# A change to a kernel

A Trainium2 kernel in raw Bass. Each change is traced through the code before it is run; then its result is given, and at the end why.

## The inputs

From the reference program:

~~~python
kernel_name = 'mk_decoder_postln_d1_seqx_r8_d06e15'
~~~

The reference program's inputs, by name, type and shape:

~~~text
x: float32 [4, 512, 128]
ctx_1024: float32 [4, 154, 128]
L0_attn_wq: float32 [128, 1024]
L0_attn_wk_down: float32 [128, 64]
L0_attn_wv_down: float32 [128, 64]
L0_attn_wk_up: float32 [32, 128]
L0_attn_wv_up: float32 [32, 128]
L0_attn_wo: float32 [1024, 128]
L0_xattn_ln_m_g: float32 [128]
L0_xattn_ln_m_b: float32 [128]
L0_xattn_ln_l_g: float32 [128]
L0_xattn_ln_l_b: float32 [128]
L0_xattn_Wq: float32 [128, 1024]
L0_xattn_Wkv: float32 [128, 2048]
L0_xattn_Wout: float32 [1024, 128]
L0_ffn_w_g: float32 [128, 8]
L0_ffn_c_fc: float32 [8, 128, 512]
L0_ffn_c_proj: float32 [8, 512, 128]
~~~

## The kernel

This version passes the check below. Parts that the changes do not touch are left out, as marked.

~~~python
from contextlib import ExitStack
import concourse.bass as bass
from concourse import mybir
ALU = mybir.AluOpType
ACT = mybir.ActivationFunctionType
AX_X = mybir.AxisListType.X
F32 = mybir.dt.float32
F32R = mybir.dt.float32r
BF16 = mybir.dt.bfloat16
U32 = mybir.dt.uint32
I32 = mybir.dt.int32
P = 128
B = 4
T = 512
D = 128
NT = T // P
TILES = B * NT
EPS = 1e-5
VOUTS = 3
HS, KVS, REP, DL = 8, 2, 4, 32
SELF_SCALE = float(D) ** -0.5
SHIFT_ROW = 3 * DL
# ... lines 23 to 26 left out
HX, DH = 16, 64
CROSS_SCALE = float(DH) ** -0.5
CTX = 154
CTX_TAIL = CTX - P
KEYS = T + CTX
KEYS_E = KEYS + 2
HALF = KEYS_E // 2
KC = (KEYS + P - 1) // P
KPAD = KC * P
TAIL = KEYS - (KC - 1) * P
PAIRS = HX // 2
STEPS = B * PAIRS
E, FF = 8, 512
FC = FF // P
CAP = 640
SLOTS = E * CAP
ST = CAP // P
SETUP_STORES = E + B + 4
DROPPED = 8192.0
# ... lines 46 to 48 left out
def norm_steps(tiles):
    return 2 * tiles + 11
class Names:
    def __init__(self, names, ring):
        self.names = names
        self.at = {n: k for k, n in enumerate(names)}
# ... lines 55 to 58 left out
    def before(self, name):
        k = self.at[name]
        if k >= self.ring:
            return self.names[k - self.ring], False
        return self.names[max(x for x in range(self.n) if x % self.ring == k)], True
def f(ap):
    return ap.bitcast(F32)
class Mem:
    def __init__(self, nc, ctx):
        self.nc, self.ctx = nc, ctx
    def sb(self, name, shape, dt=F32):
        return self.ctx.enter_context(self.nc.sbuf_tensor(name, shape, dt))
    def pb(self, name, shape):
        return self.ctx.enter_context(self.nc.psum_tensor(name, shape, F32))
    def sem(self, name):
        return self.ctx.enter_context(self.nc.semaphore(name))
    def split(self, name, shape):
        return self.sb(name + "_hi", shape, F32R), self.sb(name + "_lo", shape, F32R)
def setup_stage(nc, I, C):
    with ExitStack() as ctx:
# ... lines 79 to 93 left out
        loaded = m.sem("loaded")
        loaded_self = m.sem("loaded_self")
        consts = m.sem("consts")
        turned = m.sem("turned")
# ... lines 98 to 101 left out
        block = ctx.enter_context(nc.Block())
        @block.sync
        def _(sp):
            sp.dma_start(wq[:], I["wq"]).then_inc(loaded_self, 16)
            sp.dma_start(wku[:], I["wk_up"]).then_inc(loaded_self, 16)
            sp.dma_start(wvu[:], I["wv_up"]).then_inc(loaded_self, 16)
            sp.dma_start(wo[:], I["wo"].rearrange("(h p) n -> p h n", p=P)).then_inc(loaded_self, 16)
            sp.dma_start(wkd[:], I["wk_down"]).then_inc(loaded_self, 16)
            sp.dma_start(C["wvd"][:], I["wv_down"]).then_inc(loaded_self, 16)
# ... lines 111 to 120 stand in the diff
                sp.dma_start(C["xslots"][e * CAP:(e + 1) * CAP, :].rearrange("(n p) d -> p n d", p=P),
                             zero[:, 0:ST, :]).then_inc(stored, 16)
            for b in range(B):
                sp.dma_start(C["vals"][b, :, TAIL:P, KC - 1, :].rearrange("s p c -> p s c"),
                             zero[0:P - TAIL, 0:PAIRS, :]).then_inc(stored, 16)
            sp.wait_ge(high, 2)
            sp.wait_ge(low, 2)
            for part, src in enumerate((stage_hi, stage_lo)):
                for kind in range(2):
                    sp.dma_start(f(C["wpair"][:, :, part, kind, :]).rearrange("s p c -> p s c"),
# ... lines 131 to 147 stand in the diff
                               pattern=[[-1, P]], channel_multiplier=1).then_inc(consts, 1)
            pool.affine_select(out=C["maskT"][:], in_=C["maskT"][:], compare_op=ALU.is_ge, fill=MASKED, base=0,
# ... lines 150 to 160 stand in the diff
                if h % 4 == 3:
                    t.then_inc(turned, 1)
            pe.transpose(pu[:, 0, :], wku[:], C["ident"][0:DL, 0:DL])
            pe.transpose(pu[:, 1, :], wvu[:], C["ident"][0:DL, 0:DL]).then_inc(turned, 1)
# ... lines 165 to 173 left out
        def _(dve):
            for k in range(2):
                dve.wait_ge(turned, k + 1)
                dve.tensor_copy(wqT[:, 4 * k:4 * k + 4, :], pq[k][:]).then_inc(copied, 1)
            dve.wait_ge(turned, 3)
            dve.tensor_copy(upT[:], pu[:]).then_inc(copied, 1)
            dve.wait_ge(loaded, 16 * 8)
            for kind, src in enumerate((cq[:], ckv[:, 0:HX * DH])):
                dve.wait_ge(high, kind + 1)
                dve.tensor_tensor(stage_lo[:, kind, :, :], src.rearrange("p (h c) -> p h c", c=DH),
                                  f(stage_hi[:, kind, :, :]), ALU.subtract).then_inc(low, 1)
# ... lines 185 to 191 stand in the diff
                                  ALU.subtract).then_inc(low, 1)
            for c in range(3):
                dve.wait_ge(high, 7 + c)
                dve.tensor_tensor(C["wk_lo"][:, :, c * DL:(c + 1) * DL], wkd[:].rearrange("p (g l) -> p g l", l=DL),
                                  f(C["wk_hi"][:, :, c * DL:(c + 1) * DL]), ALU.subtract).then_inc(low, 1)
            dve.wait_ge(combined, 2)
# ... lines 198 to 210 stand in the diff
            for c in range(3):
                act.activation(C["wk_hi"][:, :, c * DL:(c + 1) * DL],
                               wkd[:].rearrange("p (g l) -> p g l", l=DL), ACT.Copy).then_inc(high, 1)
# ... lines 214 to 219 left out
class Count:
    def __init__(self, sem, per, ahead=1):
        self.sem, self.per, self.ahead, self.n = sem, per, ahead, 0
    def credit(self, eng):
        eng.sem_inc(self.sem, self.per * self.ahead)
    def now(self, eng, i, k):
        eng.wait_ge(self.sem, (i + self.ahead) * self.per + k)
    def before(self, eng, i, k, turns=1):
        eng.wait_ge(self.sem, (i + self.ahead - turns) * self.per + k)
    def done(self, ins):
        self.n += 1
        ins.then_inc(self.sem, 1)
    def own(self, eng, i, at=None):
        eng.wait_ge(self.sem, (i + self.ahead) * self.per + (self.n - 1) % self.per + 1)
        if at is not None:
            eng.sem_inc(at, 1)
class Norm:
# ... lines 237 to 239 left out
        self.mv = m.sb("mv_" + name, [P, tiles, 2])
# ... lines 241 to 243 left out
    def moments(self, dve, i, step, held, tiles):
        for k, t in enumerate(tiles):
            step.done(dve.bn_stats(self.stats[0:t.shape[0], k, :], t))
        step.own(dve, i, held)
        for k, t in enumerate(tiles):
            step.done(dve.bn_aggr(self.mv[0:t.shape[0], k, :], self.stats[0:t.shape[0], k, :]))
        step.own(dve, i)
        step.done(dve.tensor_scalar(self.half[:], self.mv[:, :, 1], EPS, 0.5, ALU.add, ALU.mult))
        step.own(dve, i)
# ... lines 253 to 256 left out
        for _ in range(3):
# ... lines 258 to 263 left out
    def apply(self, dve, tiles, outs, done, first=0):
        for k, (t, o) in enumerate(zip(tiles, outs), first):
            n = t.shape[0]
            done.done(dve.tensor_scalar(o, t, self.mv[0:n, k, 0:1], self.root[0:n, k:k + 1], ALU.subtract, ALU.mult))
def self_stage(nc, I, C):
# ... lines 269 to 282 stand in the diff
        y = m.sb("y", [P, NT, D])
# ... lines 284 to 301 stand in the diff
        low = Count(m.sem("low"), 3 + HS)
        xT_done = Count(m.sem("xT_done"), 1)
        vlat_done = Count(m.sem("vlat_done"), 1)
# ... lines 305 to 307 left out
        o_done = Count(m.sem("o_done"), KVS)
        rden_done = Count(m.sem("rden_done"), KVS)
        oT_done = Count(m.sem("oT_done"), KVS)
        y_done = Count(m.sem("y_done"), 1)
        step = Count(m.sem("step"), HS)
        tail_step = Count(m.sem("tail_step"), norm_steps(NT + 2) + norm_steps(NT) + 1)
        held = m.sem("held")
# ... lines 315 to 325 left out
        block = ctx.enter_context(nc.Block())
# ... lines 327 to 342 left out
        def ps(name):
# ... lines 344 to 349 left out
        def turns(eng, body, tail):
            body(0, first=True)
            with eng.Fori(1, B) as i:
                body(i)
# ... lines 354 to 375 stand in the diff
                c.credit(sp)
            with sp.Fori(0, B) as i:
                x1_done.now(sp, i, NT)
                sp.dma_start(C["x1all"][:, bass.ds(i, 1), :, :], x1[:, None, :, :]).then_inc(x1_kept.sem, 16)
                kv_high.now(sp, i, 2)
                kv_low.now(sp, i, 2)
                sp.dma_start(f(C["kv_hi"][:, bass.ds(i, 1), :]), f(kvT_hi[:, None, 0:KEYS_E])).then_inc(kv_kept.sem, 16)
                sp.dma_start(f(C["kv_lo"][:, bass.ds(i, 1), :]), f(kvT_lo[:, None, 0:KEYS_E])).then_inc(kv_kept.sem, 16)
                for c in range(KC):
# ... lines 385 to 387 left out
                    sp.dma_start(C["vals"][bass.ds(i, 1), :, 0:n, c, :].rearrange("b s p c -> p (b s) c"),
                                 vout[0:n, c % VOUTS, :].rearrange("p (s c) -> p s c", s=PAIRS)).then_inc(v_kept[c % VOUTS].sem, 16)
# ... lines 390 to 393 left out
        def _(pe):
# ... lines 395 to 397 left out
            def begin(i, name, names=U, banks=ring):
                other, earlier = names.before(name)
# ... lines 400 to 682 left out
def cross_stage(nc, I, C):
    F_AT = {n: k for k, n in enumerate(FRONT)}
    NF = len(FRONT)
    with ExitStack() as ctx:
# ... lines 687 to 691 left out
        ka = [m.sb(f"ka{s}", [P, 2, KPAD], F32R) for s in range(2)]
        kb = [m.sb(f"kb{s}", [P, 2, KPAD], F32R) for s in range(2)]
        nmax = m.sb("nmaxx", [P, 2, NT, P])
# ... lines 695 to 702 left out
        w_in = [m.sem(f"w_in{s}") for s in range(2)]
        v_in = [m.sem(f"v_in{s}") for s in range(2)]
        zeroed = m.sem("zeroedx")
        unit = Count(m.sem("unitx"), NF, 2)
# ... lines 707 to 716 left out
        summed = Count(m.sem("summed"), 2 * (KC - 1), 2)
# ... lines 718 to 721 left out
        norm = Count(m.sem("norm"), 1, 2)
        block = ctx.enter_context(nc.Block())
# ... lines 724 to 727 left out
        own = [slice(0, DH), slice(DH, P)]
# ... lines 729 to 742 left out
        def _(sp):
            def load(j, s, u, first=False, last=False):
                unit.before(sp, j, F_AT["k"] + 1, 2)
                sp.dma_start(f(w[s][:]).rearrange("p a b c -> p (a b c)"),
                             f(C["wpair"][bass.ds(j % PAIRS, 1)]).rearrange("s p a b c -> p (s a b c)")).then_inc(w_in[s], 16)
                o_done.before(sp, j, 1, 2)
                sp.dma_start(v[s][:].rearrange("p k c -> p (k c)"),
# ... lines 750 to 763 stand in the diff
                    one = other[h].start
                    pool.memset(f(kb[s][one:one + 1, h, :]), 1.0).then_inc(zeroed, 1)
            def sums(j, s, u, first=False, last=False):
                den_done.before(pool, j, 1, 2)
                for c in range(1, KC):
                    expd.now(pool, j, 2 * c + 2)
                    for h in range(2):
# ... lines 771 to 773 left out
                        summed.done(pool.tensor_tensor(psum[s][0:n, h, :], probs[0:n, h, 0, :] if c == 1 else psum[s][0:n, h, :],
                                                       probs[0:n, h, c, :], ALU.add))
            turns(pool, sums)
        @block.tensor
# ... lines 778 to 784 stand in the diff
                count.now(pe, j, n) if k >= 2 else count.before(pe, j, n)
                return front_of(s, name)
            def project(j, s, kind, out, cols):
                hi, lo = w[s][:, 0, kind, :], w[s][:, 1, kind, :]
                khi = C["kv_hi"][:, bass.ds(j // PAIRS, 1), cols].rearrange("p b n -> p (b n)")
                klo = C["kv_lo"][:, bass.ds(j // PAIRS, 1), cols].rearrange("p b n -> p (b n)")
                pe.matmul(out, hi, khi, start=True, stop=False)
                pe.matmul(out, hi, klo, start=False, stop=False)
                return pe.matmul(out, lo, khi, start=False, stop=True)
            def queries(j, s, u):
                pe.wait_ge(w_in[s], 16 * (u + 1))
# ... lines 796 to 846 left out
            def step(j, s, u, first=False, last=False):
# ... lines 848 to 876 left out
                if not last:
                    max_row(n, ns, 1)
# ... lines 879 to 884 stand in the diff
                    max_row(0, 0, 0)
            max_row(0, 0, 1)
# ... lines 887 to 889 left out
        def _(act):
# ... lines 891 to 911 left out
            def exponential(j, c, h):
                score.now(act, j, 2 * c + h + 1)
                summed.before(act, j, 2 * (max(c, 1) - 1) + h + 1)
                rows = P if c < KC - 1 else TAIL
# ... lines 916 to 940 left out
        def _(dve):
# ... lines 942 to 972 left out
            def step(j, s, u, first=False, last=False):
# ... lines 974 to 979 left out
                if not first:
                    reciprocals(j - 1)
# ... lines 982 to 988 stand in the diff
            maxima(0, 0, 1)
            turns(dve, step)
# ... lines 991 to 1000 stand in the diff
        x2T = m.sb("x2T", [P, T])
        norm = Norm(m, "x2", NT)
# ... lines 1003 to 1077 stand in the diff
                    step.done(dve.max(top[:, t, :], lg[:, t, :]))
                step.own(dve, i, held)
# ... lines 1080 to 1135 stand in the diff
            def then(ins):
# ... lines 1137 to 1171 stand in the diff
        m = Mem(nc, ctx)
        xe = [m.sb(f"xe{s}", [P, ST, D]) for s in range(2)]
        wf = [m.sb(f"wf{s}", [P, FF]) for s in range(2)]
# ... lines 1175 to 1181 left out
        x_in = [m.sem(f"xe_in{s}") for s in range(2)]
        w_in = [m.sem(f"we_in{s}") for s in range(2)]
        turned = Count(m.sem("turned_e"), 1, 2)
# ... lines 1185 to 1187 left out
        y_done = Count(m.sem("y_done_e"), 1, 2)
        y_out = Count(m.sem("y_out"), 2, 2)
        y_kept = [Count(m.sem(f"y_kept{s}"), 16, 1) for s in range(2)]
        block = ctx.enter_context(nc.Block())
# ... lines 1192 to 1196 left out
        def _(sp):
            def load(e, s, i):
                turned.before(sp, e, 1, 2)
                sp.dma_start(xe[s][:], C["xslots"].rearrange("(e n p) d -> e p n d", p=P, n=ST)[bass.ds(e, 1)]
                             .rearrange("e p n d -> p (e n) d")).then_inc(x_in[s], 16)
                y_done.before(sp, e, 1, 2)
                sp.dma_start(wf[s][:], I["c_fc"][bass.ds(e, 1)].rearrange("e p n -> p (e n)")).then_inc(w_in[s], 16)
                sp.dma_start(wp[s][:], I["c_proj"][bass.ds(e, 1)].rearrange("e (c p) d -> p (e c) d", p=P)).then_inc(w_in[s], 16)
            turns(sp, load)
        @block.gpsimd
        def _(pool):
            for c in y_kept:
                c.credit(pool)
        @block.tensor
        def _(pe):
            for c in (turned, h_done, y_done):
                c.credit(pe)
            def expert(e, s, i):
# ... lines 1215 to 1236 left out
        def _(act):
            for c in (act_done,):
                c.credit(act)
            def expert(e, s, i):
                for c in range(FC):
                    h_done.now(act, e, c + 1)
                    if c == 0:
                        y_done.before(act, e, 1)
                    act_done.done(act.activation(hT[:, c, :].rearrange("p (k n) -> p k n", k=2), ps_h[c % 2][:, :, 0:N2], ACT.Gelu))
                y_out.now(act, e, 2)
                act.dma_start(C["yslots"].rearrange("(e n p) d -> e p n d", p=P, n=ST)[bass.ds(e, 1)]
                              .rearrange("e p n d -> p (e n) d"), ye[s][:]).then_inc(y_kept[s].sem, 16)
            turns(act, expert)
            for c in y_kept:
                act.wait_ge(c.sem, 16 * (E // 2 + 1))
        @block.vector
        def _(dve):
            for c in (xeT_done, y_out):
                c.credit(dve)
            def expert(e, s, i):
                turned.now(dve, e, 1)
                xeT_done.done(dve.tensor_copy(xeT[s][:, 0:T], ps_x[:, 0, :]))
                xeT_done.done(dve.tensor_copy(xeT[s][:, T:CAP], ps_x[:, 1, 0:CAP - T]))
                y_done.now(dve, e, 1)
                y_kept[s].before(dve, i, 16)
                y_out.done(dve.tensor_copy(ye[s][:, 0:NT, :], ps_y[:, 0, :].rearrange("p (n d) -> p n d", n=NT)))
                y_out.done(dve.tensor_copy(ye[s][:, NT:ST, :], ps_y[:, 1:2, 0:D]))
            turns(dve, expert)
def combine_stage(nc, I, C, out):
    with ExitStack() as ctx:
# ... lines 1267 to 1269 left out
        norm = Norm(m, "x3", NT)
        got = [m.sem(f"got{b}") for b in range(B)]
        step = Count(m.sem("stepf"), 2 * NT + norm_steps(NT))
        held = m.sem("heldf")
        z_done = Count(m.sem("z_done"), NT)
        stored = m.sem("storedf")
        block = ctx.enter_context(nc.Block())
        @block.gpsimd
        def _(pool):
            for b in range(B):
                for k in range(2):
# ... lines 1281 to 1287 stand in the diff
            for b in range(B):
                z_done.now(sp, b, NT)
                sp.dma_start(out[b].rearrange("(n p) d -> p n d", p=P), z[:, b * NT:(b + 1) * NT, :]).then_inc(stored, 16)
            sp.wait_ge(stored, 16 * B)
        @block.vector
        def _(dve):
            for c in (step, z_done):
                c.credit(dve)
            for b in range(B):
# ... lines 1297 to 1304 left out
                yt = [y[:, t, :] for t in range(b * NT, (b + 1) * NT)]
# ... lines 1306 to 1310 left out
def common(m):
    C = {}
    C["ident"] = m.sb("ident", [P, P])
    C["ident_b"] = m.sb("ident_b", [P, P], BF16)
    C["mask"] = m.sb("mask", [P, P], BF16)
    C["maskT"] = m.sb("maskT", [P, P], BF16)
    C["ones"] = m.sb("ones", [P, P])
# ... lines 1318 to 1323 stand in the diff
def self_common(m, C):
    C["aq_hi"], C["aq_lo"] = m.split("aq", [P, HS, P])
    C["wk_hi"], C["wk_lo"] = m.split("wk", [P, KVS, P])
    C["wv_hi"], C["wv_lo"] = m.split("wv", [P, HX * DH])
    C["wvd"] = m.sb("wvd", [P, KVS * DL])
    C["bo"] = m.sb("bo", [P, KVS, D])
    C["xall"] = m.sb("xall", [P, TILES, D])
# ... lines 1331 to 1336 stand in the diff
        C = common(m)
        late_common(m, C)
        dram = lambda name, shape, dt=F32: nc.dram_tensor(name, shape, dt, kind="Internal").ap()
# ... lines 1340 to 1342 left out
        C["vals"] = dram("vals", (B, PAIRS, P, KC, P))
        with ExitStack() as early:
            self_common(Mem(nc, early), C)
# ... lines 1346 to 1363 stand in the diff
          "L0_xattn_ln_m_b": "ln_m_b", "L0_xattn_ln_l_g": "ln_l_g", "L0_xattn_ln_l_b": "ln_l_b", "L0_xattn_Wq": "Wq",
          "L0_xattn_Wkv": "Wkv", "L0_xattn_Wout": "Wout", "L0_ffn_w_g": "w_g", "L0_ffn_c_fc": "c_fc",
          "L0_ffn_c_proj": "c_proj"}
def kernel(**inputs):
# ... lines 1368 to 1372 left out
    arrays, I = {}, {}
    for name, short in INPUTS.items():
        a = np.ascontiguousarray(inputs[name])
        arrays[f"in_{name}"] = a
        I[short] = nc.dram_tensor(f"in_{name}", a.shape, mb.dt.from_np(a.dtype), kind="ExternalInput").ap()
# ... lines 1378 to 1380 left out
~~~

## The check

Each version is built for the chip and then run in the instruction-level simulator with its race detector on. The run must end, and the outputs must be finite and agree with the reference within bounds. A version can fail by a data race, a semaphore race, a deadlock, NaN or inf, wrong values, a read of memory that it has not written, or a refusal by the build. The simulator fills memory that was never written with NaN and refuses most reads of bytes that still belong to an earlier tile.

## Change 1, to the kernel above

~~~diff
--- before.py
+++ after.py
@@ -111,10 +111,6 @@
             sp.dma_start(cq[:], I["Wq"]).then_inc(loaded, 16)
             sp.dma_start(ckv[:], I["Wkv"]).then_inc(loaded, 16)
             sp.dma_start(C["xall"][:], I["x"].rearrange("b (n p) d -> p (b n) d", p=P)).then_inc(loaded, 16)
-            sp.dma_start(C["gb"][:, 0:1], I["ln_l_g"].rearrange("(p a) -> p a", a=1)).then_inc(loaded, 16)
-            sp.dma_start(C["gb"][:, 1:2], I["ln_l_b"].rearrange("(p a) -> p a", a=1)).then_inc(loaded, 16)
-            sp.dma_start(C["gb"][:, 2:3], I["ln_m_g"].rearrange("(p a) -> p a", a=1)).then_inc(loaded, 16)
-            sp.dma_start(C["gb"][:, 3:4], I["ln_m_b"].rearrange("(p a) -> p a", a=1)).then_inc(loaded, 16)
             sp.dma_start(C["wg"][:], I["w_g"]).then_inc(loaded, 16)
             sp.wait_ge(consts, 1)
             for e in range(E):
@@ -131,17 +127,19 @@
                                  f(src[:, kind, :, :]).rearrange("p (s h) c -> p s (h c)", h=2)).then_inc(stored, 16)
         @block.gpsimd
         def _(pool):
+            pool.dma_start(C["xs"][:], I["x"][0].rearrange("(n p) d -> p n d", p=P)).then_inc(C["x_in"], 16)
             pool.memset(zero[:], 0.0).then_inc(consts, 1)
             pool.memset(C["ident"][:], 0.0).then_inc(consts, 1)
             pool.memset(C["mask"][:], 0.0).then_inc(consts, 1)
             pool.memset(C["maskT"][:], 0.0).then_inc(consts, 1)
             pool.memset(C["ones"][:], 1.0).then_inc(consts, 1)
             pool.memset(C["upper"][:], 0.0).then_inc(consts, 1)
+            pool.iota(C["expert_u"][:], pattern=[[1, E]], base=0, channel_multiplier=0).then_inc(consts, 1)
             pool.memset(C["aq_hi"][:].bitcast(F32), 0.0).then_inc(consts, 1)
             pool.memset(C["aq_lo"][:].bitcast(F32), 0.0).then_inc(consts, 1)
             pool.memset(C["wk_hi"][:].bitcast(F32), 0.0).then_inc(consts, 1)
             pool.memset(C["wk_lo"][:].bitcast(F32), 0.0).then_inc(consts, 1)
-            pool.wait_ge(consts, 10)
+            pool.wait_ge(consts, 11)
             pool.affine_select(out=C["ident"][:], in_=C["ident"][:], compare_op=ALU.not_equal, fill=1.0, base=0,
                                pattern=[[-1, P]], channel_multiplier=1).then_inc(consts, 1)
             pool.affine_select(out=C["mask"][:], in_=C["mask"][:], compare_op=ALU.is_ge, fill=MASKED, base=0,
@@ -150,11 +148,21 @@
                                pattern=[[1, P]], channel_multiplier=-1).then_inc(consts, 1)
             pool.affine_select(out=C["upper"][:], in_=C["upper"][:], compare_op=ALU.is_ge, fill=1.0, base=0,
                                pattern=[[-1, P]], channel_multiplier=1).then_inc(consts, 1)
-            pool.wait_ge(consts, 14)
+            pool.wait_ge(consts, 15)
             pool.tensor_copy(C["ident_b"][:], C["ident"][:]).then_inc(consts, 1)
+            pool.tensor_copy(C["expert"][:], C["expert_u"][:]).then_inc(consts, 1)
+            kop, zeroed = C["kop"], C["zeroed"]
+            pool.memset(C["nmax"][:], 0.0).then_inc(zeroed, 1)
+            pool.memset(f(C["kvT_hi"][:, KEYS_E:KPAD]), 0.0).then_inc(zeroed, 1)
+            pool.memset(f(C["kvT_lo"][:, KEYS_E:KPAD]), 0.0).then_inc(zeroed, 1)
+            pool.memset(C["norm1"].mv[:], 0.0).then_inc(zeroed, 1)
+            pool.wait_ge(zeroed, 4)
+            pool.memset(f(kop[SHIFT_ROW:P, :, :]), 0.0).then_inc(zeroed, 1)
+            pool.wait_ge(zeroed, 5)
+            pool.memset(f(kop[SHIFT_ROW:SHIFT_ROW + 1, :, :]), 1.0).then_inc(zeroed, 1)
         @block.tensor
         def _(pe):
-            pe.wait_ge(consts, 14)
+            pe.wait_ge(consts, 15)
             pe.wait_ge(loaded_self, 16 * 6)
             for h in range(HS):
                 t = pe.transpose(pq[h // 4][:, h % 4, :], wq[:, h * D:(h + 1) * D], C["ident"][:])
@@ -185,7 +193,7 @@
             dve.wait_ge(high, 3)
             dve.tensor_tensor(C["wv_lo"][:], ckv[:, HX * DH:], f(C["wv_hi"][:]), ALU.subtract).then_inc(low, 1)
             dve.wait_ge(combined, 1)
-            dve.wait_ge(consts, 10)
+            dve.wait_ge(consts, 11)
             for c in range(3):
                 dve.wait_ge(high, 6)
                 dve.tensor_tensor(C["aq_lo"][:, :, c * DL:(c + 1) * DL], pa[:], f(C["aq_hi"][:, :, c * DL:(c + 1) * DL]),
@@ -198,13 +206,15 @@
             dve.tensor_copy(C["bo"][:], pv[:]).then_inc(low, 1)
         @block.scalar
         def _(act):
+            for k, name in enumerate(("ln_l_g", "ln_l_b", "ln_m_g", "ln_m_b")):
+                act.dma_start(C["gb"][:, k:k + 1], I[name].rearrange("(p a) -> p a", a=1)).then_inc(loaded, 16)
             act.wait_ge(loaded, 16 * 8)
             for kind, src in enumerate((cq[:], ckv[:, 0:HX * DH])):
                 act.activation(stage_hi[:, kind, :, :], src.rearrange("p (h c) -> p h c", c=DH),
                                ACT.Copy).then_inc(high, 1)
             act.activation(C["wv_hi"][:], ckv[:, HX * DH:], ACT.Copy).then_inc(high, 1)
             act.wait_ge(combined, 1)
-            act.wait_ge(consts, 10)
+            act.wait_ge(consts, 11)
             for c in range(3):
                 act.activation(C["aq_hi"][:, :, c * DL:(c + 1) * DL], pa[:], ACT.Copy).then_inc(high, 1)
             act.wait_ge(loaded_self, 16 * 6)
@@ -269,14 +279,12 @@
     U, W = SELF_UNITS, TAIL_UNITS
     with ExitStack() as ctx:
         m = Mem(nc, ctx)
-        xs = m.sb("xs", [P, NT, D])
+        xs, kop, nmax, norm1, kvT_hi, kvT_lo = (C[k] for k in ("xs", "kop", "nmax", "norm1", "kvT_hi", "kvT_lo"))
         cs = m.sb("cs", [P, 2, D])
         xT = m.sb("xT", [P, T])
         xT_hi, xT_lo = m.split("xTs", [P, T])
-        kop = m.sb("kop", [P, KVS, T], F32R)
         qop = m.sb("qop", [P, 4, T], F32R)
         vlat = m.sb("vlat", [P, NT, KVS * DL])
-        nmax = m.sb("nmax", [P, 2, NT, P])
         probs = m.sb("probs", [P, HS, SELF_W])
         rden = m.sb("rden", [P, T])
         oT = m.sb("oT", [P, KVS, T])
@@ -284,18 +292,15 @@
         x1 = m.sb("x1", [P, NT, D])
         lat = m.sb("lat", [P, NT, D])
         cn = m.sb("cn", [P, 2, D])
-        norm1 = Norm(m, "x1", NT + 2)
         norm2 = Norm(m, "lat", NT)
         kvf = m.sb("kvf", [P, KEYS_E])
-        kvT_hi, kvT_lo = m.split("kvT", [P, KPAD])
         vout = m.sb("vout", [P, VOUTS, HX * DH])
         ring = [m.pb(f"ring{k}", [P, T]) for k in range(RING)]
         tail_ring = [m.pb(f"tail_ring{k}", [P, T]) for k in range(TAIL_RING)]
         o_ps = m.pb("o_ps", [P, T])
         den_ps = m.pb("den_ps", [P, T])
-        x_in = m.sem("x_in")
+        x_in, zeroed = C["x_in"], C["zeroed"]
         c_in = m.sem("c_in")
-        zeroed = m.sem("zeroed")
         unit = Count(m.sem("unit"), U.n)
         tail_unit = Count(m.sem("tail_unit"), W.n)
         high = Count(m.sem("high"), 3 + HS)
@@ -354,22 +359,16 @@
             tail(B - 1)
         @block.gpsimd
         def _(pool):
-            pool.memset(norm1.mv[:], 0.0).then_inc(zeroed, 1)
-            pool.memset(nmax[:], 0.0).then_inc(zeroed, 1)
-            pool.wait_ge(zeroed, 2)
-            pool.memset(f(kop[SHIFT_ROW:P, :, :]), 0.0).then_inc(zeroed, 1)
-            pool.wait_ge(zeroed, 3)
-            pool.memset(f(kvT_hi[:, KEYS_E:KPAD]), 0.0).then_inc(zeroed, 1)
-            pool.memset(f(kvT_lo[:, KEYS_E:KPAD]), 0.0).then_inc(zeroed, 1)
-            pool.wait_ge(zeroed, 5)
-            pool.memset(f(kop[SHIFT_ROW:SHIFT_ROW + 1, :, :]), 1.0).then_inc(zeroed, 1)
-            with pool.Fori(0, B) as i:
+            def context(i):
+                pool.dma_start(cs[:, 0, :], I["ctx"][bass.ds(i, 1), 0:P, :].rearrange("b p d -> p (b d)")).then_inc(c_in, 16)
+                pool.dma_start(cs[0:CTX_TAIL, 1, :],
+                               I["ctx"][bass.ds(i, 1), P:CTX, :].rearrange("b p d -> p (b d)")).then_inc(c_in, 16)
+            context(0)
+            with pool.Fori(1, B) as i:
                 unit.before(pool, i, U.at["xT"] + 1)
                 pool.dma_start(xs[:], I["x"][bass.ds(i, 1), :, :].rearrange("b (n p) d -> p (b n) d", p=P)).then_inc(x_in, 16)
                 cn_done.before(pool, i, 2)
-                pool.dma_start(cs[:, 0, :], I["ctx"][bass.ds(i, 1), 0:P, :].rearrange("b p d -> p (b d)")).then_inc(c_in, 16)
-                pool.dma_start(cs[0:CTX_TAIL, 1, :],
-                               I["ctx"][bass.ds(i, 1), P:CTX, :].rearrange("b p d -> p (b d)")).then_inc(c_in, 16)
+                context(i)
         @block.sync
         def _(sp):
             for c in (x1_kept, kv_kept, *v_kept):
@@ -750,14 +749,12 @@
                              C["vals"].rearrange("b s p k c -> (b s) p (k c)")[bass.ds(j, 1)].rearrange("s p c -> p (s c)")
                              ).then_inc(v_in[s], 16)
             turns(sp, load)
+            sp.dma_start(C["wout"][:], I["Wout"].rearrange("(s p) n -> p s n", p=P)).then_inc(C["wout_in"], 16)
         @block.gpsimd
         def _(pool):
             summed.credit(pool)
-            for s in range(2):
-                pool.memset(f(kb[s][:]), 0.0).then_inc(zeroed, 1)
-                pool.memset(f(ka[s][:, :, KEYS_E:KPAD]), 0.0).then_inc(zeroed, 1)
+            pool.memset(nmax[:], 0.0).then_inc(zeroed, 1)
             pool.memset(probs[:, :, KC - 1, :], 0.0).then_inc(zeroed, 1)
-            pool.memset(nmax[:], 0.0).then_inc(zeroed, 1)
             pool.wait_ge(zeroed, 6)
             for s in range(2):
                 for h in range(2):
@@ -778,7 +775,6 @@
         def _(pe):
             for c in (unit, score, o_done, den_done):
                 c.credit(pe)
-            pe.wait_ge(zeroed, 10)
             def begin(j, s, name):
                 k = F_AT[name]
                 count, n = readers[FRONT[(k - 2) % NF]]
@@ -879,6 +875,7 @@
                 values(j, s, u, 5)
             queries(0, 0, 0)
             keys(0, 0)
+            pe.wait_ge(zeroed, 10)
             for k in range(2 * NT):
                 maxima(0, 0, k, False)
                 if k == 5:
@@ -982,7 +979,10 @@
                 outputs(j, s)
                 if not first:
                     normalise(j - 1, 1 - s)
-            dve.wait_ge(zeroed, 10)
+            for s in range(2):
+                dve.memset(f(kb[s][:]), 0.0).then_inc(zeroed, 1)
+                dve.memset(f(ka[s][:, :, KEYS_E:KPAD]), 0.0).then_inc(zeroed, 1)
+            dve.wait_ge(zeroed, 6)
             q_low(0, 0)
             k_low(0, 0)
             maxima(0, 0, 0)
@@ -991,10 +991,8 @@
             reciprocals(STEPS - 1)
             normalise(STEPS - 1, 1)
 def close_stage(nc, I, C):
-    names = ["out", "back", "turn", "logit"]
     with ExitStack() as ctx:
         m = Mem(nc, ctx)
-        wout = m.sb("wout", [P, PAIRS, D])
         t1 = m.sb("t1", [P, T])
         y = m.sb("yc", [P, NT, D])
         x2 = m.sb("x2", [P, NT, D])
@@ -1003,75 +1001,109 @@
         lg = m.sb("lg", [P, NT, E])
         top = m.sb("top", [P, NT, E])
         idx = m.sb("idx", [P, NT, E], U32)
-        ps = [m.pb(f"cps{k}", [P, T]) for k in range(4)]
-        w_in = m.sem("wout_in")
-        unit = Count(m.sem("cunit"), 4)
+        topf = m.sb("topf", [P, NT, 2])
+        choice = m.sb("choice", [P, NT, 2, E])
+        sums = m.sb("sums", [P, NT + 1, 2, E])
+        placed = m.sb("placed", [P, NT, 2, E])
+        rank = m.sb("rankc", [P, NT, 2])
+        over = m.sb("overc", [P, NT])
+        slotf = m.sb("slotfc", [P, NT])
+        slot = m.sb("slotc", [P, NT], U32)
+        out_ps, back_ps, turn_ps, logit_ps = [m.pb(f"cps{k}", [P, T]) for k in range(4)]
+        place_ps = m.pb("place_ps", [P, NT, 2, E])
+        out_done = Count(m.sem("out_done"), 1)
         t1_done = Count(m.sem("t1_done"), 1)
+        back_done = Count(m.sem("back_done"), 1)
         y_done = Count(m.sem("y_donec"), 1)
-        step = Count(m.sem("stepc"), norm_steps(NT) + 2 * NT + 2)
+        step = Count(m.sem("stepc"), norm_steps(NT) + 2 * NT + 8)
         held = m.sem("heldc")
         x2_done = Count(m.sem("x2_done"), NT)
-        x2_kept = Count(m.sem("x2_kept"), 16)
+        x2_kept = Count(m.sem("x2_kept"), NT)
+        turned = Count(m.sem("turnedc"), 1)
         x2T_done = Count(m.sem("x2T_done"), 1)
+        logit_done = Count(m.sem("logit_done"), 1)
         lg_done = Count(m.sem("lg_done"), 1)
+        topf_done = Count(m.sem("topf_done"), 1)
+        choice_done = Count(m.sem("choice_done"), 1)
+        summed = Count(m.sem("summedc"), NT + 1)
+        places = Count(m.sem("places"), 1)
+        placed_done = Count(m.sem("placed_done"), 1)
+        slot_done = Count(m.sem("slot_donec"), 1)
+        sent = Count(m.sem("sent"), 1)
+        cleared = m.sem("cleared")
         block = ctx.enter_context(nc.Block())
-        @block.sync
-        def _(sp):
-            x2_kept.credit(sp)
-            sp.dma_start(wout[:], I["Wout"].rearrange("(s p) n -> p s n", p=P)).then_inc(w_in, 16)
-            with sp.Fori(0, B) as i:
-                x2_done.now(sp, i, NT)
-                sp.dma_start(C["x2all"][:, bass.ds(i * NT, NT), :], x2[:]).then_inc(x2_kept.sem, 16)
-            sp.wait_ge(x2_kept.sem, 16 * (B + 1))
         @block.tensor
         def _(pe):
-            unit.credit(pe)
-            pe.wait_ge(w_in, 16)
-            with pe.Fori(0, B) as i:
+            for c in (out_done, back_done, turned, logit_done, places):
+                c.credit(pe)
+            pe.wait_ge(C["wout_in"], 16)
+            def project(i):
                 t1_done.before(pe, i, 1)
                 for s in range(PAIRS):
-                    last = pe.matmul(ps[0][:], wout[:, s, :], C["oall"][:, bass.ds(i * PAIRS + s, 1), :].rearrange("p a n -> p (a n)"),
+                    last = pe.matmul(out_ps[:], C["wout"][:, s, :],
+                                     C["oall"][:, bass.ds(i * PAIRS + s, 1), :].rearrange("p a n -> p (a n)"),
                                      start=(s == 0), stop=(s == PAIRS - 1))
-                unit.done(last)
+                out_done.done(last)
+            def body(i, last=False):
                 t1_done.now(pe, i, 1)
                 y_done.before(pe, i, 1)
                 for t in range(NT):
-                    last = pe.transpose(ps[1][:, t * P:(t + 1) * P], t1[:, t * P:(t + 1) * P], C["ident"][:])
-                unit.done(last)
+                    ins = pe.transpose(back_ps[:, t * P:(t + 1) * P], t1[:, t * P:(t + 1) * P], C["ident"][:])
+                back_done.done(ins)
+                if not last:
+                    project(i + 1)
                 x2_done.now(pe, i, NT)
                 x2T_done.before(pe, i, 1)
                 for t in range(NT):
-                    last = pe.transpose(ps[2][:, t * P:(t + 1) * P], x2[:, t, :], C["ident"][:])
-                unit.done(last)
+                    ins = pe.transpose(turn_ps[:, t * P:(t + 1) * P], x2[:, t, :], C["ident"][:])
+                turned.done(ins)
                 x2T_done.now(pe, i, 1)
                 lg_done.before(pe, i, 1)
                 for t in range(NT):
-                    last = pe.matmul(ps[3][:, t * E:(t + 1) * E], x2T[:, t * P:(t + 1) * P], C["wg"][:], start=True, stop=True)
-                unit.done(last)
+                    ins = pe.matmul(logit_ps[:, t * E:(t + 1) * E], x2T[:, t * P:(t + 1) * P], C["wg"][:], start=True, stop=True)
+                logit_done.done(ins)
+                choice_done.now(pe, i, 1)
+                placed_done.before(pe, i, 1)
+                summed.now(pe, i, NT)
+                flat = lambda x: x.rearrange("p n k e -> p (n k e)")
+                pe.matmul(flat(place_ps[:]), C["upper"][:], flat(choice[:]), start=True, stop=False)
+                places.done(pe.matmul(flat(place_ps[:]), C["ones"][:], flat(sums[:, 0:NT, :, :]), start=False, stop=True))
+            project(0)
+            with pe.Fori(0, B - 1) as i:
+                body(i)
+            body(B - 1, last=True)
         @block.scalar
         def _(act):
-            x2T_done.credit(act)
+            for c in (t1_done, x2_kept, x2T_done, lg_done):
+                c.credit(act)
             with act.Fori(0, B) as i:
-                unit.now(act, i, 3)
-                x2T_done.done(act.activation(x2T[:], ps[2][:], ACT.Copy))
+                out_done.now(act, i, 1)
+                back_done.before(act, i, 1)
+                t1_done.done(act.activation(t1[:], out_ps[:], ACT.Copy))
+                turned.now(act, i, 1)
+                logit_done.before(act, i, 1)
+                x2T_done.done(act.activation(x2T[:], turn_ps[:], ACT.Copy))
+                for t in range(NT):
+                    x2_kept.done(act.activation(C["x2all"][:, bass.ds(i * NT + t, 1), :].rearrange("p a d -> p (a d)"),
+                                                x2[:, t, :], ACT.Copy))
+                logit_done.now(act, i, 1)
+                topf_done.before(act, i, 1)
+                lg_done.done(act.activation(lg[:], logit_ps[:, 0:NT * E].rearrange("p (n e) -> p n e", n=NT), ACT.Copy))
         @block.vector
         def _(dve):
-            for c in (t1_done, y_done, step, x2_done, lg_done):
+            for c in (y_done, step, x2_done, topf_done, choice_done, placed_done, slot_done):
                 c.credit(dve)
             with dve.Fori(0, B) as i:
-                unit.now(dve, i, 1)
-                t1_done.done(dve.tensor_copy(t1[:], ps[0][:]))
-                unit.now(dve, i, 2)
-                y_done.done(dve.tensor_tensor(y[:], ps[1][:].rearrange("p (n d) -> p n d", n=NT),
+                back_done.now(dve, i, 1)
+                y_done.done(dve.tensor_tensor(y[:], back_ps[:].rearrange("p (n d) -> p n d", n=NT),
                                               C["x1all"][:, bass.ds(i, 1), :, :].rearrange("p b n d -> p (b n) d"), ALU.add))
                 y_done.now(dve, i, 1)
-                yt = [y[:, t, :] for t in range(NT)]
-                norm.moments(dve, i, step, held, yt)
+                rows = [y[:, t, :] for t in range(NT)]
+                norm.moments(dve, i, step, held, rows)
                 norm.roots(dve, i, step)
-                x2_kept.before(dve, i, 16)
-                norm.apply(dve, yt, [x2[:, t, :] for t in range(NT)], x2_done)
-                unit.now(dve, i, 4)
-                lg_done.done(dve.tensor_copy(lg[:], ps[3][:, 0:NT * E].rearrange("p (n e) -> p n e", n=NT)))
+                x2_kept.before(dve, i, NT)
+                sent.before(dve, i, 1)
+                norm.apply(dve, rows, [x2[:, t, :] for t in range(NT)], x2_done)
                 lg_done.now(dve, i, 1)
                 dve.sem_inc(held, 1)
                 for t in range(NT):
@@ -1080,56 +1112,88 @@
                 for t in range(NT):
                     step.done(dve.max_index(idx[:, t, :], top[:, t, :], lg[:, t, :]))
                 step.own(dve, i)
-                step.done(dve.tensor_copy(C["topv"][:, :, bass.ds(i * NT, NT)], top[:, :, 0:2].rearrange("p n k -> p k n")))
-                step.done(dve.tensor_copy(C["topi"][:, :, bass.ds(i * NT, NT)], idx[:, :, 0:2].rearrange("p n k -> p k n")))
-                assert step.n == step.per
-def route_stage(nc, I, C):
-    K2 = 2 * TILES
+                topf_done.done(dve.tensor_copy(topf[:], idx[:, :, 0:2]))
+                step.done(dve.tensor_copy(C["topv"][:, bass.ds(i * NT, NT), :], top[:, :, 0:2]))
+                topf_done.now(dve, i, 1)
+                summed.before(dve, i, NT + 1)
+                choice_done.done(dve.tensor_tensor(choice[:], topf[:].unsqueeze(3).broadcast_to([P, NT, 2, E]),
+                                                   C["expert"][:].unsqueeze(1).unsqueeze(1).broadcast_to([P, NT, 2, E]),
+                                                   ALU.is_equal))
+                step.done(dve.tensor_copy(C["topi"][:, bass.ds(i * NT, NT), :], topf[:]))
+                choice_done.now(dve, i, 1)
+                step.done(dve.tensor_copy(C["second"][:, bass.ds(i * NT, NT), :], choice[:, :, 1, :]))
+                places.now(dve, i, 1)
+                placed_done.done(dve.tensor_tensor(placed[:], place_ps[:], choice[:], ALU.mult))
+                placed_done.now(dve, i, 1)
+                step.done(dve.tensor_reduce(rank[:], placed[:], AX_X, ALU.add))
+                step.own(dve, i)
+                step.done(dve.tensor_scalar(over[:], rank[:, :, 0], float(CAP), None, ALU.is_ge))
+                step.done(dve.scalar_tensor_tensor(out=slotf[:], in0=topf[:, :, 0], scalar=float(CAP), in1=rank[:, :, 0],
+                                                   op0=ALU.mult, op1=ALU.add))
+                step.done(dve.tensor_copy(C["rank"][:, bass.ds(i * NT, NT), :], rank[:]))
+                step.own(dve, i)
+                slot_done.done(dve.scalar_tensor_tensor(out=slot[:], in0=over[:], scalar=DROPPED, in1=slotf[:],
+                                                        op0=ALU.mult, op1=ALU.add))
+                slot_done.now(dve, i, 1)
+                step.done(dve.tensor_copy(C["slot"][:, 0, bass.ds(i * NT, NT)], slot[:]))
+                assert step.n == step.per, step.n
+        @block.gpsimd
+        def _(pool):
+            for c in (summed, sent):
+                c.credit(pool)
+            pool.memset(sums[:, NT, :, :], 0.0).then_inc(cleared, 1)
+            pool.wait_ge(cleared, 1)
+            with pool.Fori(0, B) as i:
+                places.before(pool, i, 1)
+                pool.sem_inc(cleared, 1)
+                summed.done(pool.tensor_copy(sums[:, 0, :, :], sums[:, NT, :, :]))
+                choice_done.now(pool, i, 1)
+                for t in range(NT):
+                    summed.now(pool, i, t + 1)
+                    summed.done(pool.tensor_tensor(sums[:, t + 1, :, :], sums[:, t, :, :], choice[:, t, :, :], ALU.add))
+                summed.now(pool, i, NT + 1)
+                slot_done.now(pool, i, 1)
+                pool.sem_inc(cleared, 1)
+                for t in range(NT):
+                    pool.indirect_dma_start(C["xslots"], bass.IndirectOffsetOnAxis(ap=slot[:, t:t + 1], axis=0),
+                                            x2[:, t, :], None, bounds_check=SLOTS - 1,
+                                            oob_is_err=False).then_inc(C["scattered"], 16)
+                pool.wait_ge(C["scattered"], 16 * NT * (i + 1))
+                pool.sem_inc(sent.sem, 1)
+            pool.tensor_copy(C["earlier"][:], sums[:, NT, :, :]).then_inc(cleared, 1)
+def route_stage(nc, C):
     with ExitStack() as ctx:
         m = Mem(nc, ctx)
-        eio = m.sb("eio", [P, E], U32)
-        ef = m.sb("ef", [P, E])
-        oh = m.sb("oh", [P, K2, E])
-        tot = m.sb("tot", [P, K2, E])
-        run = [m.sb(f"run{k}", [P, K2, E]) for k in range(2)]
-        rank = m.sb("rank", [P, K2])
-        over = m.sb("over", [P, K2])
-        slotf = m.sb("slotf", [P, K2])
+        ahead = m.sb("ahead", [P, E])
+        behind = m.sb("behind", [P, TILES, E])
+        base = m.sb("base", [P, TILES])
+        slotf = m.sb("slotf", [P, TILES])
         e2 = m.sb("e2", [P, TILES])
         den = m.sb("denr", [P, TILES])
-        ps_u = m.pb("ps_u", [P, K2, E])
-        ps_t = m.pb("ps_t", [P, K2, E])
+        ps = m.pb("ps_r", [P, E])
         pool_done = m.sem("pool_done")
         step = m.sem("stepr")
-        oh_done = m.sem("oh_done")
         counted = m.sem("counted")
         diff_done = m.sem("diff_done")
         exp_done = m.sem("exp_done")
         slot_done = m.sem("slot_done")
-        scattered = m.sem("scattered")
         block = ctx.enter_context(nc.Block())
         @block.gpsimd
         def _(pool):
-            pool.iota(eio[:], pattern=[[1, E]], base=0, channel_multiplier=0).then_inc(pool_done, 1)
+            pool.wait_ge(slot_done, 1)
+            for t in range(TILES):
+                pool.indirect_dma_start(C["xslots"], bass.IndirectOffsetOnAxis(ap=C["slot"][:, 1, t:t + 1], axis=0),
+                                        C["x2all"][:, t, :], None, bounds_check=SLOTS - 1,
+                                        oob_is_err=False).then_inc(C["scattered"], 16)
             pool.memset(C["yg"][:], 0.0).then_inc(pool_done, 1)
-            pool.wait_ge(slot_done, 1)
-            for k in range(2):
-                for t in range(TILES):
-                    n = k * TILES + t
-                    pool.indirect_dma_start(C["xslots"], bass.IndirectOffsetOnAxis(ap=C["slot"][:, n:n + 1], axis=0),
-                                            C["x2all"][:, t, :], None, bounds_check=SLOTS - 1,
-                                            oob_is_err=False).then_inc(scattered, 16)
-            pool.wait_ge(scattered, 16 * K2)
+            pool.wait_ge(C["scattered"], 16 * 2 * TILES)
         @block.scalar
         def _(act):
             act.wait_ge(diff_done, 1)
             act.activation(e2[:], e2[:], ACT.Exp).then_inc(exp_done, 1)
         @block.tensor
         def _(pe):
-            pe.wait_ge(oh_done, 1)
-            flat = oh[:].rearrange("p n e -> p (n e)")
-            pe.matmul(ps_u[:].rearrange("p n e -> p (n e)"), C["upper"][:], flat, start=True, stop=True)
-            pe.matmul(ps_t[:].rearrange("p n e -> p (n e)"), C["ones"][:], flat, start=True, stop=True).then_inc(counted, 1)
+            pe.matmul(ps[:], C["ones"][:], C["earlier"][:, 0, :], start=True, stop=True).then_inc(counted, 1)
         @block.vector
         def _(dve):
             n = [0]
@@ -1137,35 +1201,25 @@
                 n[0] += 1
                 ins.then_inc(step, 1)
                 dve.wait_ge(step, n[0])
-            topi = C["topi"][:].rearrange("p k n -> p (k n)")
-            dve.tensor_tensor(e2[:], C["topv"][:, 1, :], C["topv"][:, 0, :], ALU.subtract).then_inc(diff_done, 1)
-            dve.wait_ge(pool_done, 1)
-            then(dve.tensor_copy(ef[:], eio[:]))
-            dve.tensor_tensor(oh[:], topi.unsqueeze(2).broadcast_to([P, K2, E]), ef[:].unsqueeze(1).broadcast_to([P, K2, E]),
-                              ALU.is_equal).then_inc(oh_done, 1)
+            dve.tensor_tensor(e2[:], C["topv"][:, :, 1], C["topv"][:, :, 0], ALU.subtract).then_inc(diff_done, 1)
             dve.wait_ge(counted, 1)
-            then(dve.tensor_copy(tot[:], ps_t[:]))
-            src, k, d = tot, 0, 1
-            while d < K2:
-                then(dve.tensor_copy(run[k][:, 0:d, :], src[:, 0:d, :]))
-                then(dve.tensor_tensor(run[k][:, d:K2, :], src[:, d:K2, :], src[:, 0:K2 - d, :], ALU.add))
-                src, k, d = run[k], 1 - k, 2 * d
-            free = run[k]
-            then(dve.tensor_tensor(src[:], src[:], tot[:], ALU.subtract))
-            then(dve.tensor_tensor(free[:], ps_u[:], src[:], ALU.add))
-            dve.wait_ge(oh_done, 1)
-            then(dve.tensor_tensor(free[:], free[:], oh[:], ALU.mult))
-            then(dve.tensor_reduce(rank[:], free[:], AX_X, ALU.add))
-            then(dve.tensor_scalar(over[:], rank[:], float(CAP), None, ALU.is_ge))
-            then(dve.scalar_tensor_tensor(out=slotf[:], in0=topi, scalar=float(CAP), in1=rank[:], op0=ALU.mult, op1=ALU.add))
-            then(dve.scalar_tensor_tensor(out=slotf[:], in0=over[:], scalar=DROPPED, in1=slotf[:], op0=ALU.mult, op1=ALU.add))
-            dve.tensor_copy(C["slot"][:], slotf[:]).then_inc(slot_done, 1)
+            then(dve.tensor_copy(ahead[:], ps[:]))
+            then(dve.tensor_tensor(behind[:], C["second"][:], ahead[:].unsqueeze(1).broadcast_to([P, TILES, E]), ALU.mult))
+            then(dve.tensor_reduce(base[:], behind[:], AX_X, ALU.add))
+            then(dve.tensor_tensor(C["rank"][:, :, 1], C["rank"][:, :, 1], base[:], ALU.add))
+            then(dve.tensor_scalar(C["over"][:], C["rank"][:], float(CAP), None, ALU.is_ge))
+            then(dve.scalar_tensor_tensor(out=slotf[:], in0=C["topi"][:, :, 1], scalar=float(CAP), in1=C["rank"][:, :, 1],
+                                          op0=ALU.mult, op1=ALU.add))
+            dve.scalar_tensor_tensor(out=C["slot"][:, 1, :], in0=C["over"][:, :, 1], scalar=DROPPED, in1=slotf[:],
+                                     op0=ALU.mult, op1=ALU.add).then_inc(slot_done, 1)
             dve.wait_ge(exp_done, 1)
             then(dve.tensor_scalar(den[:], e2[:], 1.0, None, ALU.add))
             then(dve.reciprocal(C["wt"][:, 0:TILES], den[:]))
-            then(dve.tensor_tensor(C["wt"][:, TILES:K2], C["wt"][:, 0:TILES], e2[:], ALU.mult))
-            then(dve.tensor_scalar(over[:], over[:], -1.0, 1.0, ALU.mult, ALU.add))
-            then(dve.tensor_tensor(C["wt"][:], C["wt"][:], over[:], ALU.mult))
+            then(dve.tensor_tensor(C["wt"][:, TILES:], C["wt"][:, 0:TILES], e2[:], ALU.mult))
+            then(dve.tensor_scalar(C["over"][:], C["over"][:], -1.0, 1.0, ALU.mult, ALU.add))
+            for k in range(2):
+                w = C["wt"][:, k * TILES:(k + 1) * TILES]
+                then(dve.tensor_tensor(w, w, C["over"][:, :, k], ALU.mult))
 def expert_stage(nc, I, C):
     N2 = CAP // 2
     with ExitStack() as ctx:
@@ -1281,7 +1335,7 @@
                     for t in range(b * NT, (b + 1) * NT):
                         n = k * TILES + t
                         pool.indirect_dma_start(C["yg"][:, n, :], None, C["yslots"],
-                                                bass.IndirectOffsetOnAxis(ap=C["slot"][:, n:n + 1], axis=0),
+                                                bass.IndirectOffsetOnAxis(ap=C["slot"][:, k, t:t + 1], axis=0),
                                                 bounds_check=SLOTS - 1, oob_is_err=False).then_inc(got[b], 16)
         @block.sync
         def _(sp):
@@ -1318,6 +1372,8 @@
     C["upper"] = m.sb("upper", [P, P])
     C["gb"] = m.sb("gb", [P, 4])
     C["wg"] = m.sb("wg", [P, E])
+    C["expert_u"] = m.sb("expert_u", [P, E], U32)
+    C["expert"] = m.sb("expert", [P, E])
     C["x1all"] = m.sb("x1all", [P, B, NT, D])
     C["kv_hi"], C["kv_lo"] = m.split("kvall", [P, B, KEYS_E])
     return C
@@ -1331,6 +1387,13 @@
     C["stage_hi"], C["stage_lo"] = m.split("stage", [P, 2, HX, DH])
     C["zero"] = m.sb("zero", [P, 8, P])
     C["stored"] = m.sem("stored")
+    C["xs"] = m.sb("xs", [P, NT, D])
+    C["kop"] = m.sb("kop", [P, KVS, T], F32R)
+    C["nmax"] = m.sb("nmax", [P, 2, NT, P])
+    C["norm1"] = Norm(m, "x1", NT + 2)
+    C["kvT_hi"], C["kvT_lo"] = m.split("kvT", [P, KPAD])
+    C["x_in"] = m.sem("x_in")
+    C["zeroed"] = m.sem("zeroed")
 def decoder(nc, I, out):
     with ExitStack() as ctx:
         m = Mem(nc, ctx)
@@ -1346,18 +1409,26 @@
             setup_stage(nc, I, C)
             self_stage(nc, I, C)
         with ExitStack() as mid:
-            C["oall"] = Mem(nc, mid).sb("oall", [P, STEPS, T])
+            mm = Mem(nc, mid)
+            C["oall"] = mm.sb("oall", [P, STEPS, T])
+            C["wout"] = mm.sb("wout", [P, PAIRS, D])
+            C["wout_in"] = mm.sem("wout_in")
             cross_stage(nc, I, C)
             close_stage(nc, I, C)
         C["yg"] = m.sb("yg", [P, 2 * TILES, D])
-        route_stage(nc, I, C)
+        route_stage(nc, C)
         expert_stage(nc, I, C)
         combine_stage(nc, I, C, out)
 def late_common(m, C):
     C["x2all"] = m.sb("x2all", [P, TILES, D])
-    C["topv"] = m.sb("topv", [P, 2, TILES])
-    C["topi"] = m.sb("topi", [P, 2, TILES])
-    C["slot"] = m.sb("slot", [P, 2 * TILES], U32)
+    C["topv"] = m.sb("topv", [P, TILES, 2])
+    C["topi"] = m.sb("topi", [P, TILES, 2])
+    C["second"] = m.sb("second", [P, TILES, E])
+    C["rank"] = m.sb("rank", [P, TILES, 2])
+    C["over"] = m.sb("over", [P, TILES, 2])
+    C["earlier"] = m.sb("earlier", [P, 2, E])
+    C["scattered"] = m.sem("scattered")
+    C["slot"] = m.sb("slot", [P, 2, TILES], U32)
     C["wt"] = m.sb("wt", [P, 2 * TILES])
 INPUTS = {"x": "x", "ctx_1024": "ctx", "L0_attn_wq": "wq", "L0_attn_wk_down": "wk_down", "L0_attn_wv_down": "wv_down",
           "L0_attn_wk_up": "wk_up", "L0_attn_wv_up": "wv_up", "L0_attn_wo": "wo", "L0_xattn_ln_m_g": "ln_m_g",
~~~

### Trace

1. Hunks in order.
 - Setup sync: four `gb` loads leave.
 - Setup pool: `C["xs"]` load, `iota` into `expert_u`, `expert` copy, six memsets on `C["zeroed"]`; `consts` 10→11, 14→15.
 - Setup scalar: the `gb` loads.
 - Self: `xs`, `kop`, `nmax`, `norm1`, `kvT` come from `C`; the pool loop is peeled.
 - Cross: `wout` load; `ka`/`kb` memsets move to vector; the tensor engine's wait moves later.
 - Close: five PSUM tensors, one counter per product, ranks and first-choice scatter inside the loop.
 - Route: only second choices.
 - Combine, commons, decoder: slot layout `[P, 2, TILES]` and new tensors.

2. `loaded`. Sync now gives `cq`, `ckv`, `xall`, `wg`, which is 4, and scalar gives 4: 8 × 16 = 128, the waited `16 * 8`. The printed waits ask for the full total, so completion order between the queues is irrelevant.

3. `consts`. Six memsets, one iota and four memsets make 11; four `affine_select` make 15. Sync's wait for 1 still meets `zero` first. `expert` is copied from `expert_u` after the waits at 11 and 15. It is read in `close_stage`, several blocks later.

4. `zeroed` in setup. `nmax`, `kvT_hi`, `kvT_lo` and `mv` give 4, `kop` rows 96 to 127 give 5, row 96 gives 6. Each overlapping write follows a wait. The total of 6 equals the old one. Could an unprinted wait on an intermediate value be misled by the new order? All six are issued in the block before `self_stage`, and the buffers and semaphore live in `early`.

5. Self pool. Trip 0 formerly waited only on credits. Now `xs` is loaded in setup (`x_in` 16) and `context(0)` runs at once. Trips 1 to 3 wait on `unit.before` and `cn_done.before` as before, so `x_in` ends at 64. `cs` has no earlier user in this block.

6. Cross zeroing. Pool gives 2 (`nmax`, `probs`), vector gives 4; pool waits 6, then writes four rows of ones, reaching 10. Six needs all six increments, as the last four follow that wait. Vector waits 6 before `q_low`; its writes to a head's own rows of `kb` would be disjoint from the ones rows at `other[h].start`. Tensor's wait at 10 now follows `queries` and `keys`, which by `project` write PSUM, and precedes `maxima`.

7. Question: can scalar, fed by `keys(0, 0)`, write `kb[0]` while vector still clears it? Formerly tensor's early wait covered that. Scalar lines 891 to 911 are left out, so neither a wait on `zeroed` nor a write to `kb` is visible. A scalar write to `ka` below `KEYS_E` would not touch the cleared tail. This stays a residual doubt; no printed line shows a conflict. Exponentials follow `score`, which follows the wait at 10.

8. `wout`. Allocated in `mid`, loaded at the end of cross sync, 16 on `wout_in`; close tensor waits 16 before the first matmul. No other name owns those bytes.

9. Close credits. Tensor credits 5 counters, scalar 4, vector 7, pool 2: 18, and 18 Counts exist. `step.per` is 19 + 8 + 8 = 35; the steps are norm 19 (8 + 1 + the unchanged roots), max 4, max_index 4, then topv, topi, second, reduce, over, slotf, rank, slot copy: 8. The assertion holds.

10. Trip 0. `project(0)` waits `t1_done` 1 (credit); scalar waits `out_done` 2, `back_done` 1, writes `t1`. Tensor waits `t1_done` 2 and transposes, then projects trip 1 behind that same value 2, so `out_ps` has been read. Vector waits `back_done` 2, writes `y`, then `x2` after `x2_kept` 4 and `sent` 1 (credits). Tensor turns `x2`; scalar writes `x2T`, `x2all`, then `lg` after `logit_done` 2 and `topf_done` 1. The chain reaches `choice`.

11. Ranks. Pool holds credit 5, copies `sums[0]` (6), adds to 10. Tensor waits `summed` 5 + 4 = 9: copy plus three adds, exactly `sums[0:4]`; pool's last add writes `sums[4]`, disjoint. Vector multiplies `place_ps` by `choice`, one PSUM input, as the Trainium skill's page on PSUM requires. Five PSUM tensors fit eight banks: four fill a bank each, and `place_ps` takes 256 bytes.

12. Trips 1 and 3. For `x2` at trip 1 vector waits `x2_kept` 8 and `sent` 2; pool raises `sent` after `scattered` 64, so both readers ended, and tensor's read precedes scalar's keep through `turned`. `choice` waits `summed` 10, and vector itself waited `places` 2. Pool refills `sums` after `places` 2. At trip 3 `project` is skipped; `scattered` is 256. No engine waits on a value raised only after its own later work.

13. Scatter. Do two DMAs on one semaphore mislead a wait? The wait counts every issued one, the full increment the Trainium skill's page on DMA demands. `slot` is rewritten only after `sent`. A dropped row has 8192 or more, beyond 5119, and is skipped. Setup's zero stores into `xslots` must land earlier; their wait is among lines left out, while their source `zero` dies with `early`.

14. Values. First-choice ranks run tile after tile with `sums[0]` carried over; second-choice ranks add `ahead`, the first-choice total per expert, through `second`. That is the old order, k outer and tile inner. All counts are below 2^24, exact in fp32.

15. Route. `scattered` ends at 16 × 32 = 512. `over` is rewritten after the slot instruction read it without a direct vector wait; four `then` waits on later vector instructions intervene, and the skill's page on tensor describes vector's queue as strict FIFO, so the read precedes. `wt` and combine's `slot[:, k, t]` index alike.

16. The growth is small in cross (`wout` 4096 bytes, `second` 512 and a little more), and the total cannot be formed. Riskiest is the in-loop scatter against rewriting `x2` and `slot`, closed by `pool.wait_ge(C["scattered"], 16 * NT * (i + 1))` followed by `sent`. The scalar doubt of step 7 would be a race on `kb`, but nothing printed establishes it. The forecast is a pass.

Verdict before the run: it passes the check (chance of passing: 74 in 100).

### Result

The version passed the check.

## Why change 1 passed

A near version failed with a data race:

~~~text
RaceCondition: Serialization hazard (Pool instruction with Q7 core 6 writing SBUF partitions 96-111 then Pool instruction with Q7 core 0 writing SBUF partitions 96-111): the earlier instruction is Pool instruction #24 and engine Pool is only synchronized with Pool instructions through #21 when the current instruction issues; two Q7 cores both reading, or both writing, the same 16 SBUF partitions at the same time can corrupt data and hang the Pool engine (seen on trn2 hardware). Make the Pool engine wait for the earlier instruction's completion before it issues the current one.
Earlier instruction:
[cut]
~~~

From that version to this one:

~~~diff
--- before.py
+++ after.py
@@ -154,8 +154,9 @@
             kop, zeroed = C["kop"], C["zeroed"]
             pool.memset(C["nmax"][:], 0.0).then_inc(zeroed, 1)
-            pool.memset(f(kop[SHIFT_ROW:P, :, :]), 0.0).then_inc(zeroed, 1)
             pool.memset(f(C["kvT_hi"][:, KEYS_E:KPAD]), 0.0).then_inc(zeroed, 1)
             pool.memset(f(C["kvT_lo"][:, KEYS_E:KPAD]), 0.0).then_inc(zeroed, 1)
             pool.memset(C["norm1"].mv[:], 0.0).then_inc(zeroed, 1)
+            pool.wait_ge(zeroed, 4)
+            pool.memset(f(kop[SHIFT_ROW:P, :, :]), 0.0).then_inc(zeroed, 1)
             pool.wait_ge(zeroed, 5)
             pool.memset(f(kop[SHIFT_ROW:SHIFT_ROW + 1, :, :]), 1.0).then_inc(zeroed, 1)
@@ -1034,5 +1035,5 @@
         @block.tensor
         def _(pe):
-            for c in (out_done, places, turned):
+            for c in (out_done, back_done, turned, logit_done, places):
                 c.credit(pe)
             pe.wait_ge(C["wout_in"], 16)
@@ -1145,4 +1146,5 @@
             with pool.Fori(0, B) as i:
                 places.before(pool, i, 1)
+                pool.sem_inc(cleared, 1)
                 summed.done(pool.tensor_copy(sums[:, 0, :, :], sums[:, NT, :, :]))
                 choice_done.now(pool, i, 1)
@@ -1152,4 +1154,5 @@
                 summed.now(pool, i, NT + 1)
                 slot_done.now(pool, i, 1)
+                pool.sem_inc(cleared, 1)
                 for t in range(NT):
                     pool.indirect_dma_start(C["xslots"], bass.IndirectOffsetOnAxis(ap=slot[:, t:t + 1], axis=0),
~~~

The easiest place to break was the Pool zeroing now in setup. `kop[SHIFT_ROW:P, :, :]` starts at partition 96, so its Q7 core 0 writes partitions 96-111, which core 6 of a memset starting at partition 0 also writes. Different tensors do not help: the deciding rule, from the message, is that two cores must not write the same 16 partitions at once. The Trainium skill's GPSIMD page says that consecutive Pool instructions are no barrier between cores.

The near version issued that `kop` memset straight after `pool.memset(C["nmax"][:], 0.0)`. The current instruction is the `kop` memset: of the printed Pool instructions only the two `kop` memsets start at partition 96, and the row of ones stands behind `pool.wait_ge(zeroed, 5)` in both versions. Without counting waits, `nmax` is likely #24 and the last `affine_select` #21 (the wait at 15). The other three hunks change credits and `pool.sem_inc` lines in `close_stage`, which put no wait ahead of that memset.

In the passing version the `kop` memset comes after the four start-0 memsets and `pool.wait_ge(zeroed, 4)`; that wait needs all four, the earlier `ident_b` and `expert` copies being ahead of them on each core. `pool.wait_ge(zeroed, 5)` then guards the row of ones. The kernel before the change had `pool.wait_ge(zeroed, 2)` ahead of the same memset and `pool.wait_ge(zeroed, 3)` after it.

On a chip. No chip run of this version is shown, and a pass in the simulator leaves that open.

The trace in hindsight. Step 4 decided it, quoting the right order and waits but judging only bytes: "Each overlapping write follows a wait" is true, yet the wait at 4 matters for partitions shared by Q7 cores, a rule the trace does not apply. Step 15 is false: "four `then` waits" intervene before `over` is rewritten; there are three (`den`, the reciprocal, the `wt` product). Step 16 names the scatter as riskiest; the near version's run shows the `kop` memset was where a small change failed. Steps 7, 13 and, for unprinted waits, 4 rested on left-out lines. The pass settles, for the simulator, the scalar doubt on `kb` and the zero-store doubt on `xslots`.

To carry over. When Pool memsets are moved or reordered, compare the start partitions of neighbouring Pool instructions: where different Q7 cores would write the same 16 partitions, look for a wait on the earlier one's completion, even if the tensors differ.
